# A change to a kernel

A Trainium2 kernel in raw Bass. Each change is traced through the code before it is run; then its result is given, and at the end why.

## The kernel

This version passes the check below. Parts that the changes do not touch are left out, as marked.

~~~python
from contextlib import ExitStack
import concourse.bass as bass
from concourse import mybir
F32 = mybir.dt.float32
F32R = mybir.dt.float32r
ALU = mybir.AluOpType
ACT = mybir.ActivationFunctionType
AX_X = mybir.AxisListType.X
P = 128
D = 512
KC = D // P
DK = 32
HC = P // DK
NCH = D // P
HALF = 2 * HC
KP = 3 * DK
PAIR = 2 * NCH
EPS = 1e-5
LAG_SPLIT = -5
LAG_LOAD_X = -6
LAG_SCORE = 3
LAG_PV = 4
LAG_OUT = 8
LAG_NORM = 9
# ... lines 25 to 32 stand in the diff
class Slot:
    def __init__(self, u, k):
        self.u, self.k = u, k
    def back(self, lag):
        return Slot(self.u, self.k - lag)
    def over(self, d, plus=0, times=1):
        return self.u * (PAIR // d * times) + (self.k // d + plus) * times
    def valid(self, n):
        return not isinstance(self.u, int) or 0 <= PAIR * self.u + self.k < n
    def is_first(self):
        return isinstance(self.u, int) and PAIR * self.u + self.k == 0
def at_least(engine, sem, value):
    if not isinstance(value, int) or value > 0:
        engine.wait_ge(sem, value)
# ... lines 47 to 50 left out
    for sem, value in waits:
# ... lines 52 to 60 left out
def v_products(nc, keep, bank, cxh, cxl, kc, m):
    wvh, wvl = keep["wvh"], keep["wvl"]
    for n, (x, w) in enumerate(((cxh, wvh), (cxh, wvl), (cxl, wvh))):
        last = nc.tensor.matmul(bank[0:m, :], x, w[:, kc, :],
                                start=(kc == 0 and n == 0), stop=(kc == KC - 1 and n == 2))
    return last
def project_context(nc, block, a, keep, kh_dram, kl_dram, v_dram, B, S2):
    NK = B * S2
# ... lines 69 to 73 left out
    PK = 2 * NT
    CX = 3
    xt, xh, xl, y, wvh, wvl, bv_row = (keep[n] for n in ("xt", "xh", "xl", "y", "wvh", "wvl", "bv_row"))
    xt_in, xh_ready, xl_ready, v_stored, v_summed, v_out, k_stored, k_low_out, wq_low = (
        keep[n] for n in ("xt_in", "xh_ready", "xl_ready", "v_stored", "v_summed", "v_out",
                          "k_stored", "k_low_out", "wq_low"))
    with ExitStack() as ctx:
        def sb(name, shape, dt):
            return ctx.enter_context(nc.sbuf_tensor(name, shape, dt))
        def sem(name):
            return keep["stack"].enter_context(nc.semaphore(name))
        cx = sb("cx", [P, CX, NK], F32)
# ... lines 86 to 91 left out
        pk = [ctx.enter_context(nc.psum_tensor(f"pk{i}", [P, D], F32)) for i in range(PK)]
        pv = [ctx.enter_context(nc.psum_tensor(f"pvv{i}", [P, D], F32)) for i in range(2)]
# ... lines 94 to 140 left out
        def _(act):
# ... lines 142 to 144 left out
            def k_high(i):
# ... lines 146 to 149 left out
                nc.scalar.activation(kth[:, c % 2, lo:hi], pk[i % PK][:, 0:hi - lo], ACT.Identity,
                                     bias=bk_col[:, c:c + 1]).then_inc(k_high_out, 1)
# ... lines 152 to 176 left out
        def _(dve):
# ... lines 178 to 199 left out
            for i, (r, n) in enumerate(tiles_v):
                dve.wait_ge(v_summed, i + 1)
                nc.vector.tensor_tensor(y[0:n, v_row(i), :], pv[i % 2][0:n, :], bv_row[0:n, :],
                                        ALU.add).then_inc(v_out, 1)
        @block.gpsimd
# ... lines 205 to 210 stand in the diff
                pool.wait_ge(sel_ready, b + 1)
                nc.gpsimd.affine_select(out=sel[:], in_=sel[:], compare_op=ALU.not_equal, fill=1.0, base=-DK * b,
                                        pattern=[[-1, DK]], channel_multiplier=1).then_inc(sel_ready, 1)
            def x_low(n):
                pool.wait_ge(xh_ready, n + 1)
                nc.gpsimd.tensor_tensor(xl[:, 0, n, :], xt[:, n % 2, :], xh[:, 0, n, :].bitcast(F32),
                                        ALU.subtract).then_inc(xl_ready, 1)
# ... lines 218 to 225 left out
        def _(pe):
            def k_products(i, kc, terms=range(3)):
                c, lo, hi = tiles_k[i]
                bank = pk[i % PK][:, 0:hi - lo]
                if hi <= N1:
                    cxh, cxl = (t[:, kc, :] for t in cx1)
                else:
# ... lines 233 to 235 left out
                    bank = bank.rearrange("p (k n) -> p k n", k=half)
                for n in terms:
                    w, x = ((wkh, cxh), (wkl, cxh), (wkh, cxl))[n]
                    last = nc.tensor.matmul(bank, w[:, kc, P * c:P * (c + 1)], x,
# ... lines 240 to 265 left out
            for i, (r, m) in enumerate(tiles_v):
                if i >= 2:
                    pe.wait_ge(v_out, i - 1)
                for kc in range(KC):
                    cxh, cxl = (t[:, kc, r:r + m] for t in cx1)
                    last = v_products(nc, keep, pv[i % 2], cxh, cxl, kc, m)
                last.then_inc(v_summed, 1)
def attend(nc, block, a, keep, kh_dram, kl_dram, v_dram, out, B, S, S2):
    NG = B * NCH
    QT = S // P
    NM = B * QT
    NS = NM - QT
    assert QT == NCH and B % 2 == 0
    SCALE = float(DK) ** -0.5
    QI = 3 * DK
    KR = QI + 1
    QB = S // DK
    wqh, wql, woh, wol, bq_col = (keep[n] for n in ("wqh", "wql", "woh", "wol", "bq_col"))
    xt, xh, xl, y, sel, minus_half, bv_row = (
        keep[n] for n in ("xt", "xh", "xl", "y", "sel", "minus_half", "bv_row"))
    ch, cl = keep["ch"], keep["cl"]
    xt_in, xh_ready, xl_ready, v_stored, v_summed, v_out, k_stored, k_low_out, wq_low = (
        keep[n] for n in ("xt_in", "xh_ready", "xl_ready", "v_stored", "v_summed", "v_out",
                          "k_stored", "k_low_out", "wq_low"))
    tiles_v = v_tiles(B, S2)
    VT = len(tiles_v)
# ... lines 292 to 294 left out
    with ExitStack() as ctx:
        def sb(name, shape, dt):
            return ctx.enter_context(nc.sbuf_tensor(name, shape, dt))
        def psum(name):
            return ctx.enter_context(nc.psum_tensor(name, [P, 512], F32))
        def sem(name):
            return ctx.enter_context(nc.semaphore(name))
        qh, ql = (sb(n, [P, 2, 2, S], F32R) for n in ("qh", "ql"))
        z = sb("z", [P, 2, HC, 2, S], F32R)
        ks = sb("ks", [P, 2, NCH * HC, S2], F32R)
# ... lines 305 to 320 stand in the diff
        kb_in = keep["kb_in"]
        ks_in = [sem(f"ks_in{i}") for i in range(2)]
        vb_in = [sem(f"vb_in{i}") for i in range(2)]
        wo_in = [sem(f"wo_in{i}") for i in range(2)]
        z_in = [sem(f"z_in{i}") for i in range(2)]
        mx_in = [sem(f"mx_in{i}") for i in range(2)]
        stored = [sem(f"stored{i}") for i in range(4)]
        rows_in = sem("rows_in")
        x_last_in = [sem(f"x_last_in{t}") for t in range(QT)]
        q_summed, a_summed, s_summed, pv_summed, o_summed = (
            sem(n) for n in ("q_summed", "a_summed", "s_summed", "pv_summed", "o_summed"))
        wo_high, qh_ready, prob_ready, ch_ready, normed = (
            sem(n) for n in ("wo_high", "qh_ready", "prob_ready", "ch_ready", "normed"))
        max_turned, part_ready, rec_ready = (sem(n) for n in ("max_turned", "part_ready", "rec_ready"))
# ... lines 335 to 349 stand in the diff
                return x_last[m.k % QT]
            return y[:, m.k % 4, :]
        def last_batch_chunk(g, lag):
            if isinstance(g.u, int) and 0 <= PAIR * g.u + g.k - lag - (NG - NCH) < NCH:
                return PAIR * g.u + g.k - lag - (NG - NCH)
            return None
        def last_tile(n):
# ... lines 357 to 362 stand in the diff
            if not isinstance(g.u, int):
                return []
            return [V_FIRST + n for n in range(V_LATE) if n == PAIR * g.u + g.k]
        def wo_in_slot(g):
            for half in range(2):
                if g.back(WO_SLOTS[half]).is_first():
# ... lines 369 to 387 left out
        def _(sp):
            def load_kb(b):
                i = b.k // NCH % 2
                all_at_least(sp, (a_summed, b.over(NCH, -1, NCH * QT)))
                src = kh_dram[b.over(NCH)]
                for j in range(HC):
                    sp.dma_start(kb[i][DK * j:DK * (j + 1), :, S2 * j:S2 * (j + 1)].bitcast(F32),
                                 src.rearrange("(c j d) k -> j d c k", j=HC, d=DK)[j]).then_inc(kb_in[i], 16)
            def load_ks(b):
                i = b.k // NCH % 2
                all_at_least(sp, (s_summed, b.over(NCH, -1, NCH * HC)))
                for part, src in enumerate((kh_dram, kl_dram, kh_dram)):
                    sp.dma_start(ks[DK * part:DK * (part + 1), i, :, :].bitcast(F32),
                                 src[b.over(NCH)].rearrange("(h d) k -> d h k", d=DK)).then_inc(ks_in[i], 16)
            def load_v(b):
                i = b.k // NCH % 2
                if isinstance(b.u, int) and PAIR * b.u + b.k <= 2 * NCH:
# ... lines 405 to 410 stand in the diff
                all_at_least(sp, (xh_ready, n.over(1, -1)), (xl_ready, n.over(1, -1)))
                sp.dma_start(xt[:, n.k % 2, :], xt_dram[n.over(1)]).then_inc(xt_in[n.k % 2], 16)
            sp.wait_ge(keep["kb0_zeroed"], 1)
            for j in range(HC):
                sp.dma_start(kb[0][DK * j:DK * (j + 1), :, S2 * j:S2 * (j + 1)].bitcast(F32),
                             kh_dram[0].rearrange("(c j d) k -> j d c k", j=HC, d=DK)[j]).then_inc(kb_in[0], 16)
            for n in range(KC, -LAG_LOAD_X):
                load_xt(Slot(0, n))
            for i in range(V_FIRST):
                r, n = tiles_v[i]
                sp.wait_ge(v_out, i + 1)
                sp.dma_start(v_dram.rearrange("b k d -> (b k) d")[r:r + n, :],
# ... lines 423 to 432 stand in the diff
                row = z[QI:KR, i, :, :, :].bitcast(F32).rearrange("o j c (t b r) -> o (j c) t b r", t=QT, r=DK)
                for b in range(P // DK):
                    sp.dma_start(row[:, :, :, b, :], nmt[DK * b:DK * b + HALF, i, :, :]).then_inc(mx_in[i], 16)
            def load_z(part, i, src):
                for j in range(HC):
                    sp.dma_start(z[DK * part:DK * (part + 1), i, j, :, :].bitcast(F32),
                                 src[DK * j:DK * (j + 1), i, :, :].bitcast(F32)).then_inc(z_in[i], 16)
# ... lines 440 to 483 left out
        def _(pe):
            def project_q(g, kc):
# ... lines 486 to 494 left out
                for n, (w, x) in enumerate(((wqh, xh), (wqh, xl), (wql, xh))):
                    last = nc.tensor.matmul(p_q[:], w[:, kc, P * c:P * (c + 1)], x[:, i, kc, :],
                                            start=(kc == 0 and n == 0), stop=(kc == KC - 1 and n == 2))
                if kc == KC - 1:
                    last.then_inc(q_summed, 1)
            def rowmax_scores(g, t):
                if t == 0:
                    if g.is_first():
                        pe.wait_ge(v_out, V_FIRST)
# ... lines 504 to 509 stand in the diff
                    pe.wait_ge(max_ready, g.over(1, 0, QT) + t - 1)
                nc.tensor.matmul(p_a[t % 2][:, 0:HC * S2], qh[:, g.k // 2 % 2, g.k % 2, P * t:P * (t + 1)],
                                 kb[g.k // NCH % 2][:, g.k % NCH, :], start=True, stop=True).then_inc(a_summed, 1)
            def scores(g, j):
                i, h = g.k // 2 % 2, HC * (g.k % NCH) + j
                if j == 0:
                    if g.is_first():
                        pe.wait_ge(const_pool, 1)
                    pe.wait_ge(z_in[i], g.over(4, 1, 16 * Z_DMAS))
                    pe.wait_ge(mx_in[i], g.over(4, 1, 16 * MX_DMAS))
                    if g.k % NCH == 0:
                        pe.wait_ge(ks_in[g.k // NCH % 2], g.over(PAIR, 1, 16 * KS_DMAS))
                at_least(pe, prob_ready, g.over(1, 0, HC) + j - 1)
                nc.tensor.matmul(p_s[j % 2][0:S2, :], ks[0:KR, g.k // NCH % 2, h, :], z[0:KR, i, j, g.k % 2, :],
                                 start=True, stop=True).then_inc(s_summed, 1)
            def values(g):
# ... lines 526 to 541 stand in the diff
                i, t = m.k // QT % 2, m.k % QT
                if kc == 0:
                    if m.is_first():
# ... lines 545 to 554 stand in the diff
                if kc == KC - 1:
                    last.then_inc(o_summed, 1)
            def project_last(c):
                pe.wait_ge(ch_ready, NG - NCH + c + 1)
                pe.wait_ge(cl_ready, NG - NCH + c + 1)
                steps = [(t, c) for t in range(QT - 1)]
                if c >= NCH - 2:
                    steps += [(QT - 1, kc) for kc in (range(NCH - 1) if c == NCH - 2 else (c,))]
                for t, kc in steps:
                    bank, left, count = last_banks[t]
                    if kc == 0:
                        pe.wait_ge(left, count)
                    for n, (x, w) in enumerate(((ch, woh), (ch, wol), (cl, woh))):
                        last = nc.tensor.matmul(bank[:], x[:, (B - 1) % 2, kc, P * t:P * (t + 1)], w[:, kc, :],
# ... lines 569 to 571 left out
            def project_v(i, kc):
                if kc == 0:
                    pe.wait_ge(v_out, i)
                m = tiles_v[i][1]
                cxh, cxl = (t[:, i - V_FIRST, kc, :] for t in keep["cx2"])
                last = v_products(nc, keep, p_o, cxh, cxl, kc, m)
                if kc == KC - 1:
                    last.then_inc(v_summed, 1)
            def slot(g):
                s, v, o = g.back(LAG_SCORE), g.back(LAG_PV), g.back(LAG_OUT)
# ... lines 582 to 594 stand in the diff
                        sums(v)
                    if o.valid(NS):
                        project_out(o, kc)
                    for i in v_in_slot(g):
                        project_v(i, kc)
                    if s.valid(NG) and g.valid(NG) and kc in (1, 2):
# ... lines 601 to 609 left out
            project_last(NCH - 1)
        @block.scalar
        def _(act):
            def exp(g, j):
                act.wait_ge(s_summed, g.over(1, 0, HC) + j + 1)
# ... lines 615 to 623 stand in the diff
                if n.k % KC == 0:
                    at_least(act, q_summed, n.over(KC, -1, NCH))
                nc.scalar.copy(xh[:, i, n.k % KC, :], xt[:, n.k % 2, :]).then_inc(xh_ready, 1)
            def q_high(g):
                i = g.k // 2 % 2
# ... lines 629 to 632 left out
                nc.scalar.activation(qh[:, i, g.k % 2, :], p_q[:], ACT.Identity,
                                     bias=bq_col[:, g.k % NCH:g.k % NCH + 1]).then_inc(qh_ready, 1)
            def ctx_high(g):
                i = g.k // NCH % 2
                act.wait_ge(cx_ready, g.over(1, 1))
                if isinstance(g.u, int) and PAIR * g.u + g.k < V_LATE:
# ... lines 639 to 654 stand in the diff
                all_at_least(act, (xh_ready, n.over(1, -1)), (xl_ready, n.over(1, -1)))
                act.dma_start(xt[:, n.k % 2, :], xt_dram[n.over(1)]).then_inc(xt_in[n.k % 2], 16)
            def load_last(t):
                if t < 2:
                    act.wait_ge(xh_ready, NG - 1 + t)
                    act.wait_ge(xl_ready, NG - 1 + t)
                if t == 3:
                    act.wait_ge(pv_summed, NG - NCH)
                act.dma_start(x_last[t], x_dram[NS + t]).then_inc(x_last_in[t], 16)
            def normalize(m):
                i = m.k % 4
                act.wait_ge(nmr_ready, m.over(1, 1))
                nc.scalar.activation(rows(m), rows(m), ACT.Identity, bias=nmr[:, i, :],
                                     scale=rstd[:, i, :]).then_inc(normed, 1)
            def store_v(i):
                r, n = tiles_v[i]
                act.wait_ge(v_out, i + 1)
                act.dma_start(v_dram.rearrange("b k d -> (b k) d")[r:r + n, :],
# ... lines 673 to 697 stand in the diff
                    split_x_high(Slot(0, KC))
                if is_last(g):
                    i = g.k // 2 % 2
                    act.wait_ge(ql_ready, NG)
                    for j in range(HC):
                        act.dma_start(z[DK * 2:DK * 3, i, j, :, :].bitcast(F32),
                                      ql[DK * j:DK * (j + 1), i, :, :].bitcast(F32)).then_inc(z_in[i], 16)
# ... lines 705 to 708 left out
                t = last_tile(g.back(LAG_LOAD_X))
                if t is not None and t < QT - 1:
                    load_last(t)
                if last_tile(g.back(-1)) == 0:
                    load_last(QT - 1)
                for kc in wo_in_slot(g):
# ... lines 715 to 723 stand in the diff
                act.wait_ge(ve_ready, NS - 4 + t + 1)
                nc.scalar.activation(xn[:, t % 2, :], x_last[t], ACT.Square, bias=ysum[:, t, :], scale=-float(D),
                                     accum_out=ssd[:, t, :]).then_inc(squared, 1)
            def normalize_last(t):
                act.wait_ge(nmr_ready, NS - 2 + t + 1)
                nc.scalar.activation(x_last[t], x_last[t], ACT.Identity, bias=nmr[:, t, :],
                                     scale=rstd[:, t, :]).then_inc(normed, 1)
            act.wait_ge(prob_ready, NG * HC)
            nc.scalar.copy(gamma_tail[:], gamma[:]).then_inc(rows_tail, 1)
# ... lines 733 to 744 left out
        def _(dve):
# ... lines 746 to 749 left out
            def add_residual(m):
                i = m.k % 4
                dve.wait_ge(o_summed, m.over(1, 1))
                dve.wait_ge(xb_ready, m.over(1, 1))
                at_least(dve, stored[i], m.over(4, 0, 16))
                if isinstance(m.u, int) and PAIR * m.u + m.k < 4:
                    dve.wait_ge(v_stored[i], v_stores(range(VT), i))
                nc.vector.scalar_tensor_tensor(out=y[:, i, :], in0=p_o[:], scalar=0.0, in1=xn[:, m.k % 2, :],
                                               op0=ALU.add, op1=ALU.add,
# ... lines 759 to 790 stand in the diff
                if g.k % 2 == 0:
                    at_least(dve, z_in[i], g.over(4, 0, 16 * Z_DMAS))
                nc.vector.scalar_tensor_tensor(
                    out=ql[:, i, g.k % 2, :], in0=p_q[:], scalar=bq_col[:, g.k % NCH:g.k % NCH + 1],
                    in1=qh[:, i, g.k % 2, :].bitcast(F32), op0=ALU.add, op1=ALU.subtract).then_inc(ql_ready, 1)
            def row_maxima(g, t):
                dve.wait_ge(a_summed, g.over(1, 0, QT) + t + 1)
# ... lines 798 to 802 left out
            def add_bv(i):
# ... lines 804 to 806 left out
                nc.vector.tensor_tensor(y[0:n, v_row(i), :], p_o[0:n, :], bv_row[0:n, :],
                                        ALU.add).then_inc(v_out, 1)
            def turn_maxima(g):
                i = g.k // 2 % 2
                dve.wait_ge(max_ready, g.over(1, 1, QT))
                at_least(dve, mx_in[i], g.over(4, 0, 16 * MX_DMAS))
                nc.vector.transpose(nmt[:, i, :, :], nm[:]).then_inc(max_turned, 1)
            def slot(g):
# ... lines 815 to 838 stand in the diff
            def add_last(t):
                dve.wait_ge(o_summed, NS + t + 1)
                dve.wait_ge(xb_last_ready, t + 1)
                dve.wait_ge(squared, NS - 4 + t + 1)
                nc.vector.scalar_tensor_tensor(out=x_last[t], in0=last_banks[t][0][:], scalar=0.0, in1=x_last[t],
                                               op0=ALU.add, op1=ALU.add, accum_out=ysum[:, t, :]).then_inc(y_ready, 1)
# ... lines 845 to 849 left out
            def center_scale(m, n):
# ... lines 851 to 853 left out
                nc.vector.scalar_tensor_tensor(out=rows(Slot(0, m)), in0=rows(Slot(0, m)), scalar=nmean[:, m % 4, :],
                                               in1=gamma_tail[:], op0=ALU.add, op1=ALU.mult).then_inc(y_last_scaled, 1)
            def divide_shift(m, n):
                dve.wait_ge(rstd_ready, m + 1)
                dve.wait_ge(y_last_scaled, n + 1)
                dve.wait_ge(rows_tail, 2)
                nc.vector.scalar_tensor_tensor(out=rows(Slot(0, m)), in0=rows(Slot(0, m)), scalar=rstd[:, m % 4, :],
                                               in1=beta_tail[:], op0=ALU.mult, op1=ALU.add).then_inc(y_last_done, 1)
            add_residual(Slot(0, NS - 2))
# ... lines 863 to 868 stand in the diff
            center_scale(NS - 2, 0)
            variance_of_squares(Slot(0, NS - 1))
            center_scale(NS - 1, 1)
            divide_shift(NS - 2, 0)
            add_last(0)
# ... lines 874 to 887 left out
            divide_shift(NS + 3, 4)
        @block.gpsimd
        def _(pool):
            context_done(pool)
            nc.gpsimd.memset(kb[1][:].bitcast(F32), 0.0).then_inc(kb1_zeroed, 1)
# ... lines 893 to 899 stand in the diff
                pool.wait_ge(xh_ready, n.over(1, 1))
                nc.gpsimd.tensor_tensor(xl[:, i, n.k % KC, :], xt[:, n.k % 2, :],
                                        xh[:, i, n.k % KC, :].bitcast(F32), ALU.subtract).then_inc(xl_ready, 1)
            def inverse_std(m):
                i = m.k % 4
                pool.wait_ge(ve_ready, m.over(1, 1))
                nc.gpsimd.tensor_tensor(rstd[:, i, :], ve[:, i, :], minus_half[:], ALU.pow).then_inc(rstd_ready, 1)
            def scale(m):
                pool.wait_ge(normed, m.over(1, 1))
                nc.gpsimd.tensor_tensor(rows(m), rows(m), gamma[:], ALU.mult).then_inc(scaled, 1)
            def shift(m):
                pool.wait_ge(scaled, m.over(1, 1))
                nc.gpsimd.tensor_tensor(rows(m), rows(m), beta[:], ALU.add).then_inc(y_done, 1)
# ... lines 913 to 919 stand in the diff
                    pool.wait_ge(rows_in, 48)
                pool.wait_ge(xn_in[m.k % 2], m.over(2, 1, 16))
                nc.gpsimd.tensor_tensor(xn[:, m.k % 2, :], xn[:, m.k % 2, :], bo[:], ALU.add).then_inc(xb_ready, 1)
            def add_bo_last(t):
                pool.wait_ge(x_last_in[t], 16)
# ... lines 925 to 936 stand in the diff
                if g.is_first():
                    split_x_low(Slot(0, KC))
                if n.valid(NG):
                    split_x_low(n)
                t = last_tile(g.back(LAG_SPLIT + 1))
                if t is not None and t < QT - 1:
                    add_bo_last(t)
                if last_tile(g) == 0:
# ... lines 945 to 951 stand in the diff
                pool.wait_ge(normed, NS - 2 + t + 1)
                nc.gpsimd.tensor_tensor(x_last[t], x_last[t], gamma[:], ALU.mult).then_inc(scaled, 1)
            def inverse_std_last(t):
                if t < 2:
                    pool.wait_ge(normed, NS - 4 + t + 1)
                else:
                    pool.wait_ge(y_last_done, t - 1)
# ... lines 959 to 973 left out
            nc.gpsimd.tensor_tensor(x_last[0], x_last[0], beta[:], ALU.add).then_inc(y_done, 1)
def xattn(nc, a, out):
    B, S, _ = a["x"].shape
    S2 = a["ctx_t"].shape[1] // B
    kh_dram = nc.dram_tensor("k_high", (D, B * S2), F32, kind="Internal").ap()
# ... lines 979 to 985 stand in the diff
                             ("xl", [P, 2, KC, S], F32R),
# ... lines 987 to 993 stand in the diff
        for n in ("ch", "cl"):
            buffer = ctx.enter_context(nc.sbuf_tensor(n, [P, part], F32R))
# ... lines 996 to 1002 stand in the diff
        keep["stack"] = ctx
        block = ctx.enter_context(nc.Block())
        project_context(nc, block, a, keep, kh_dram, kl_dram, v_dram.rearrange("b k d -> (b k) d"), B, S2)
        attend(nc, block, a, keep, kh_dram, kl_dram, v_dram, out, B, S, S2)
def kernel(**inputs):
# ... lines 1008 to 1025 left out
~~~

## The check

Each version is built for the chip and then run in the instruction-level simulator with its race detector on. The run must end, and the outputs must be finite and agree with the reference within bounds. A version can fail by a data race, a semaphore race, a deadlock, NaN or inf, wrong values, a read of memory that it has not written, or a refusal by the build. The simulator fills memory that was never written with NaN and refuses most reads of bytes that still belong to an earlier tile. The race detector takes semaphore waits and drains, with what follows from them, as order. Queue order serves between TensorE's matmuls and transposes, except in the row-tile case below; on another engine it does not order a compute instruction's write after an earlier compute instruction's read, whatever the distance. It also counts as data races, when nothing orders them, two engines on one PSUM bank and 32-partition quadrant, reads included; two matmuls from different row tiles of one tiling mode into one bank and quadrant; and two Pool instructions in which different Q7 cores both read or both write the same 16 partitions, the cores being counted from each operand's start partition. A wait on an engine's compute instruction covers its earlier compute instructions. Most reads of SBUF or PSUM bytes last written under another tensor's name are refused, padding included.

## Change 1, to the kernel above

~~~diff
--- before.py
+++ after.py
@@ -25,8 +25,8 @@
 LAG_NORMALIZE = 10
 LAG_SCALE = 11
 LAG_STORE = 11
-WO_SLOTS = (4, 6)
-ROWS_SLOT = 5
+WO_SLOTS = (4, 5)
+ROWS_SLOT = 8
 V_FIRST = 2
 V_LATE = 8
 WARM = 3
@@ -205,6 +205,7 @@
         def _(pool):
             nc.gpsimd.memset(keep["kb0"][:].bitcast(F32), 0.0).then_inc(keep["kb0_zeroed"], 1)
             nc.gpsimd.memset(keep["minus_half"][:], -0.5)
+            nc.gpsimd.memset(keep["eps"][:], EPS).then_inc(keep["eps_set"], 1)
             sel = keep["sel"]
             nc.gpsimd.memset(sel[:], 0.0).then_inc(sel_ready, 1)
             for b in range(KP // DK):
@@ -305,16 +306,20 @@
         kb = [keep["kb0"], sb("kb1", [P, NCH, HC * S2], F32R)]
         vb = sb("vb", [P, 2, D], F32)
         nm, nmt = sb("nm", [P, QT, DK], F32), sb("nmt", [P, 2, QT, DK], F32)
-        prob = sb("prob", [P, HC, S], F32)
-        part = sb("part", [KP, HC * QB], F32)
-        rec = sb("rec", [P, QB], F32)
+        prob = sb("prob", [P, 2, HC, S], F32)
+        part = sb("part", [KP, 2, HC * QB], F32)
+        rec = sb("rec", [P, 2, QB], F32)
         rden = sb("rden", [P, S], F32)
-        cx = sb("cxt", [P, S], F32)
-        xn = sb("xn", [P, 2, D], F32)
-        gamma, beta, bo = (sb(n, [P, D], F32) for n in ("gamma_row", "beta_row", "bo_row"))
+        cx = sb("cxt", [P, 2, S], F32)
         ve, rstd, nmr = (sb(n, [P, 4, 1], F32) for n in ("ve", "rstd", "nmr"))
-        ysum, ssd, nmean = (sb(n, [P, 4, 1], F32) for n in ("ysum", "ssd", "nmean"))
-        p_q, p_v, p_den, p_o = (psum(n) for n in ("p_q", "p_v", "p_den", "p_o"))
+        ysum, ssd, nmean, over_d = (sb(n, [P, 4, 1], F32) for n in ("ysum", "ssd", "nmean", "over_d"))
+        keep["v_weights"].close()
+        xn = ctx.enter_context(nc.sbuf_tensor("xn", [P, 2, D], F32, side="right"))
+        gamma, beta, bo = (ctx.enter_context(nc.sbuf_tensor(n, [P, D], F32, side="right"))
+                           for n in ("gamma_row", "beta_row", "bo_row"))
+        wo_raw = [cx[:, 0, :], rden[:], vb[:, 1, :], cx[:, 1, :]]
+        p_q, p_o = (psum(n) for n in ("p_q", "p_o"))
+        p_v = [psum(f"p_v{i}") for i in range(2)]
         p_s = [psum(f"p_s{i}") for i in range(2)]
         p_a = [psum(f"p_a{i}") for i in range(2)]
         xn_in = [sem(f"xn_in{i}") for i in range(2)]
@@ -335,15 +340,15 @@
         squared, const_pool = sem("squared"), sem("const_pool")
         ql_ready, max_ready, rden_ready, cx_ready, y_ready, stats_ready = (
             sem(n) for n in ("ql_ready", "max_ready", "rden_ready", "cx_ready", "y_ready", "stats_ready"))
-        mv_ready, ve_ready, nmr_ready, const_dve, y_last_scaled, y_last_done, nmean_ready, rows_tail = (
-            sem(n) for n in ("mv_ready", "ve_ready", "nmr_ready", "const_dve", "y_last_scaled", "y_last_done", "nmean_ready", "rows_tail"))
+        mv_ready, ve_ready, nmr_ready, const_dve, y_last_scaled, y_last_done, nmean_ready, rows_tail, over_d_ready = (
+            sem(n) for n in ("mv_ready", "ve_ready", "nmr_ready", "const_dve", "y_last_scaled", "y_last_done", "nmean_ready", "rows_tail", "over_d_ready"))
         xb_ready, rstd_ready, scaled, y_done, cl_ready, kb1_zeroed, xb_last_ready, wo_low = (
             sem(n) for n in ("xb_ready", "rstd_ready", "scaled", "y_done", "cl_ready", "kb1_zeroed",
                              "xb_last_ready", "wo_low"))
         Z_DMAS, KB_DMAS, KS_DMAS, MX_DMAS = 3 * HC, HC, 3, P // DK
         last_banks = [(p_q, ql_ready, NG), (p_a[0], max_ready, NG * QT), (p_a[1], max_ready, NG * QT),
                       (p_s[0], prob_ready, NG * HC)]
-        gamma_tail, beta_tail = p_s[1], p_den
+        gamma_tail, beta_tail = p_s[1], p_v[1]
         x_last = [xt[:, 0, :], xt[:, 1, :], bv_row[:], vb[:, B % 2, :]]
         def rows(m):
             if isinstance(m.u, int) and PAIR * m.u + m.k >= NS:
@@ -357,6 +362,12 @@
             if isinstance(n.u, int) and 0 <= PAIR * n.u + n.k - NG < QT:
                 return PAIR * n.u + n.k - NG
             return None
+        den_pair = p_a[0][:, HC * S2:HC * S2 + 2 * QB]
+        den_single = p_v[1][:, 0:QB]
+        def single(v):
+            return isinstance(v.u, int) and PAIR * v.u + v.k >= NG - LAG_PV
+        def pair_end(v):
+            return v.over(1, 1) if single(v) else Slot(v.u, v.k | 1).over(1, 1)
         def is_last(c):
             return isinstance(c.u, int) and PAIR * c.u + c.k == NG - 1
         def v_in_slot(g):
@@ -405,6 +416,8 @@
                     tiles = [i for i in range(VT) if b.u or tiles_v[i][0] < S2 * (b.k // NCH + 1)]
                     for j in sorted(set(v_row(i) for i in tiles)):
                         sp.wait_ge(v_stored[j], v_stores(tiles, j))
+                if b.back(NCH).is_first():
+                    sp.wait_ge(wo_low, KC)
                 all_at_least(sp, (pv_summed, b.over(NCH, -1, NCH)))
                 sp.dma_start(vb[0:S2, i, :], v_dram[b.over(NCH)]).then_inc(vb_in[i], 16)
             def load_xt(n):
@@ -423,10 +436,7 @@
                              y[0:n, v_row(i), :]).then_inc(v_stored[v_row(i)], 16)
             context_done(sp)
             def load_wo(kc):
-                if kc >= 2:
-                    sp.wait_ge(wo_high, kc - 1)
-                    sp.wait_ge(wo_low, kc - 1)
-                sp.dma_start(xn[:, kc % 2, :], a["Wo"][P * kc:P * (kc + 1), :]).then_inc(wo_in[kc % 2], 16)
+                sp.dma_start(wo_raw[kc], a["Wo"][P * kc:P * (kc + 1), :]).then_inc(wo_in[kc % 2], 16)
             def load_maxima(c):
                 i = c.k // 2 % 2
                 all_at_least(sp, (max_turned, c.over(2, 1)))
@@ -504,6 +514,8 @@
                     pe.wait_ge(qh_ready, g.over(1, 1))
                     if g.k % NCH == 0:
                         pe.wait_ge(kb_in[g.k // NCH % 2], g.over(PAIR, 1, 16 * KB_DMAS))
+                if t == 0 and g.k % 2 == 1 and g.back(LAG_PV).valid(NG):
+                    pe.wait_ge(rec_ready, g.back(LAG_PV).over(1, 1))
                 if t < 2:
                     at_least(pe, max_ready, g.over(1, -1, QT) + t + 3)
                 else:
@@ -526,16 +538,27 @@
                 pe.wait_ge(prob_ready, g.over(1, 1, HC))
                 if g.k % NCH == 0:
                     pe.wait_ge(vb_in[g.k // NCH % 2], g.over(PAIR, 1, 16))
-                at_least(pe, cx_ready, g.over(1))
+                bank = p_v[0] if single(g) else p_v[g.k % 2]
                 for j in range(HC):
                     h = HC * (g.k % NCH) + j
-                    nc.tensor.matmul(p_v[DK * j:DK * (j + 1), :], vb[0:S2, g.k // NCH % 2, DK * h:DK * (h + 1)],
-                                     prob[0:S2, j, :], start=True, stop=True)
+                    nc.tensor.matmul(bank[DK * j:DK * (j + 1), :], vb[0:S2, g.k // NCH % 2, DK * h:DK * (h + 1)],
+                                     prob[0:S2, g.k % 2, j, :], start=True, stop=True)
+            def values_of_pair(g):
+                at_least(pe, cx_ready, g.over(1, -1))
+                values(g.back(1))
+                values(g)
+                pe.wait_ge(part_ready, g.over(1, 1))
+                at_least(pe, rec_ready, g.over(1, -1))
+                at_least(pe, max_ready, g.over(1, LAG_PV, QT) - 1)
+                for j in range(HC):
+                    last = nc.tensor.matmul(den_pair[DK * j:DK * (j + 1), :].rearrange("p (i r) -> p i r", r=QB), sel[:],
+                                            part[:, :, QB * j:QB * (j + 1)], start=True, stop=True)
+                last.then_inc(pv_summed, 2)
             def sums(g):
                 pe.wait_ge(part_ready, g.over(1, 1))
                 at_least(pe, rec_ready, g.over(1))
                 for j in range(HC):
-                    last = nc.tensor.matmul(p_den[DK * j:DK * (j + 1), 0:QB], sel[:], part[:, QB * j:QB * (j + 1)],
+                    last = nc.tensor.matmul(den_single[DK * j:DK * (j + 1), :], sel[:], part[:, g.k % 2, QB * j:QB * (j + 1)],
                                             start=True, stop=True)
                 last.then_inc(pv_summed, 1)
             def project_out(m, kc):
@@ -545,10 +568,10 @@
                         pe.wait_ge(v_out, VT)
                         pe.wait_ge(wo_high, KC)
                         pe.wait_ge(wo_low, KC)
-                    if t == 0:
-                        pe.wait_ge(ch_ready, m.over(QT, 1, KC))
-                        pe.wait_ge(cl_ready, m.over(QT, 1, KC))
                     at_least(pe, y_ready, m.over(1))
+                if t == 0:
+                    pe.wait_ge(ch_ready, m.over(QT, 0, KC) + kc + 1)
+                    pe.wait_ge(cl_ready, m.over(QT, 0, KC) + kc + 1)
                 for n, (x, w) in enumerate(((ch, woh), (ch, wol), (cl, woh))):
                     last = nc.tensor.matmul(p_o[:], x[:, i, kc, P * t:P * (t + 1)], w[:, kc, :],
                                             start=(kc == 0 and n == 0), stop=(kc == KC - 1 and n == 2))
@@ -582,13 +605,13 @@
                 if g.valid(NG):
                     for kc in range(KC):
                         project_q(g, kc)
-                if v.valid(NG) and g.valid(NG):
-                    values(v)
-                    sums(v)
+                if v.valid(NG) and g.valid(NG) and g.k % 2 == 1:
+                    values_of_pair(v)
                 if s.valid(NG):
                     scores(s, 0)
                     scores(s, 1)
                 if not g.valid(NG):
+                    pe.wait_ge(cx_ready, v.over(1))
                     values(v)
                 for kc in range(KC):
                     if kc == 2 and not g.valid(NG):
@@ -615,9 +638,9 @@
                 if j == 0:
                     if g.is_first():
                         act.wait_ge(const_pool, 2)
-                    at_least(act, pv_summed, g.over(1))
-                    at_least(act, part_ready, g.over(1))
-                nc.scalar.activation(prob[0:S2, j, :], p_s[j % 2][0:S2, :], ACT.Exp, scale=SCALE).then_inc(prob_ready, 1)
+                    at_least(act, pv_summed, pair_end(g.back(2)))
+                    at_least(act, part_ready, g.over(1, -1))
+                nc.scalar.activation(prob[0:S2, g.k % 2, j, :], p_s[j % 2][0:S2, :], ACT.Exp, scale=SCALE).then_inc(prob_ready, 1)
             def split_x_high(n):
                 i = n.k // KC % 2
                 act.wait_ge(xt_in[n.k % 2], n.over(2, 1, 16))
@@ -639,16 +662,24 @@
                     act.wait_ge(v_summed, V_FIRST + PAIR * g.u + g.k + 1)
                 if g.k % NCH == 0:
                     at_least(act, o_summed, g.over(NCH, -1, QT))
-                nc.scalar.copy(ch[:, i, g.k % NCH, :], cx[:]).then_inc(ch_ready, 1)
+                nc.scalar.copy(ch[:, i, g.k % NCH, :], cx[:, g.k % 2, :]).then_inc(ch_ready, 1)
             def square(m):
                 i = m.k % 4
                 act.wait_ge(y_ready, m.over(1, 1))
                 nc.scalar.activation(xn[:, m.k % 2, :], y[:, i, :], ACT.Square, bias=ysum[:, i, :], scale=-float(D),
                                      accum_out=ssd[:, i, :]).then_inc(squared, 1)
+            def variance(m):
+                i = m.k % 4
+                act.wait_ge(squared, m.over(1, 1))
+                nc.scalar.activation(ve[:, i, :], ssd[:, i, :], ACT.Identity, bias=keep["eps"][:],
+                                     scale=1.0 / D ** 3).then_inc(ve_ready, 1)
+            def mean_over_std(m):
+                i = m.k % 4
+                act.wait_ge(rstd_ready, m.over(1, 1))
+                nc.scalar.mul(over_d[:, i, :], rstd[:, i, :], -1.0 / D).then_inc(over_d_ready, 1)
+                act.wait_ge(over_d_ready, m.over(1, 1))
+                nc.scalar.activation(nmr[:, i, :], ysum[:, i, :], ACT.Copy, scale=over_d[:, i, :]).then_inc(nmr_ready, 1)
             def load_residual(m):
-                if m.is_first():
-                    act.wait_ge(wo_low, KC)
-                    act.wait_ge(wo_high, KC)
                 all_at_least(act, (squared, m.over(1, -1)))
                 act.dma_start(xn[:, m.k % 2, :], x_dram[m.over(1)]).then_inc(xn_in[m.k % 2], 16)
             def load_xt(n):
@@ -673,25 +704,41 @@
                              y[0:n, v_row(i), :]).then_inc(v_stored[v_row(i)], 16)
             def split_wo_high(kc):
                 act.wait_ge(wo_in[kc % 2], 16 * (kc // 2 + 1))
-                nc.scalar.copy(keep["woh"][:, kc, :], xn[:, kc % 2, :]).then_inc(wo_high, 1)
+                nc.scalar.copy(keep["woh"][:, kc, :], wo_raw[kc]).then_inc(wo_high, 1)
             act.wait_ge(keep["bq_in"], 16)
+            act.wait_ge(keep["eps_set"], 1)
             context_done(act)
             def slot(g):
                 s, v, m, n = g.back(LAG_SCORE), g.back(LAG_PV), g.back(LAG_NORM), g.back(LAG_SPLIT)
+                w = v.back(1)
+                if g.back(ROWS_SLOT).is_first():
+                    act.wait_ge(v_summed, VT)
+                    load_residual(Slot(0, 0))
+                    load_residual(Slot(0, 1))
+                    for row, src in ((bo, "bo"), (gamma, "ln_gamma"), (beta, "ln_beta")):
+                        act.dma_start(row[:], a[src].partition_broadcast(P)).then_inc(rows_in, 16)
                 if g.valid(NG):
                     q_high(g)
+                if g.k % 2 == 0 and w.valid(NG) and not single(w):
+                    ctx_high(w)
                 if s.valid(NG):
                     exp(s, 0)
                     exp(s, 1)
                 if m.valid(NS):
                     square(m)
-                if g.back(LAG_NORM - 2).valid(NS):
+                    if g.valid(NG):
+                        variance(m)
+                if g.back(LAG_NORM - 2).valid(NS) and not g.back(ROWS_SLOT - 1).is_first() and not g.back(ROWS_SLOT).is_first():
                     load_residual(g.back(LAG_NORM - 2))
                 if s.valid(NG):
                     exp(s, 2)
                     exp(s, 3)
-                if v.valid(NG):
+                if g.k % 2 == 1 and w.valid(NG) and not single(w):
+                    ctx_high(w)
+                if v.valid(NG) and single(v):
                     ctx_high(v)
+                if g.back(LAG_NORMALIZE).valid(NS) and g.valid(NG):
+                    mean_over_std(g.back(LAG_NORMALIZE))
                 if g.back(LAG_NORMALIZE).valid(NS):
                     normalize(g.back(LAG_NORMALIZE))
                 if g.is_first():
@@ -715,9 +762,6 @@
                     split_wo_high(kc)
                 for i in v_in_slot(g.back(1)):
                     store_v(i)
-                if g.back(ROWS_SLOT).is_first():
-                    for row, src in ((gamma, "ln_gamma"), (beta, "ln_beta"), (bo, "bo")):
-                        act.dma_start(row[:], a[src].partition_broadcast(P)).then_inc(rows_in, 16)
             run(act, slot, NG + LAG_PV - 1)
             def square_last(t):
                 act.wait_ge(y_ready, NS + t + 1)
@@ -759,32 +803,44 @@
                                                accum_out=ysum[:, i, :]).then_inc(y_ready, 1)
             def sum_keys(g):
                 dve.wait_ge(prob_ready, g.over(1, 1, HC))
-                at_least(dve, pv_summed, g.over(1))
-                nc.vector.tensor_reduce(part[:], prob[0:KP, :, :].rearrange("p h (i r) -> p (h i) r", r=DK),
+                at_least(dve, pv_summed, pair_end(g.back(2)))
+                nc.vector.tensor_reduce(part[:, g.k % 2, :], prob[0:KP, g.k % 2, :, :].rearrange("p h (i r) -> p (h i) r", r=DK),
                                         AX_X, ALU.add, apply_transpose=True).then_inc(part_ready, 1)
             def invert_sums(g):
                 dve.wait_ge(pv_summed, g.over(1, 1))
-                at_least(dve, rden_ready, g.over(1))
-                nc.vector.reciprocal(rec[:], p_den[:, 0:QB]).then_inc(rec_ready, 1)
-                dve.wait_ge(rec_ready, g.over(1, 1))
+                at_least(dve, rden_ready, g.over(1, 0 if single(g) else -1))
+                if single(g):
+                    nc.vector.reciprocal(rec[:, g.k % 2, :], den_single).then_inc(rec_ready, 1)
+                else:
+                    nc.vector.reciprocal(rec[:], den_pair.rearrange("p (i r) -> p i r", r=QB)).then_inc(rec_ready, 2)
+            def spread(g):
+                dve.wait_ge(rec_ready, pair_end(g))
                 at_least(dve, cx_ready, g.over(1))
+                if g.is_first():
+                    dve.wait_ge(wo_low, KC // 2)
                 nc.vector.transpose(rden[:].rearrange("p (i r) -> p i r", r=DK),
-                                    rec[:].unsqueeze(2).broadcast_to([P, QB, DK])).then_inc(rden_ready, 1)
+                                    rec[:, g.k % 2, :].unsqueeze(2).broadcast_to([P, QB, DK])).then_inc(rden_ready, 1)
             def variance_of_squares(m):
                 i = m.k % 4
+                if PAIR * m.u + m.k == NG - LAG_NORM:
+                    dve.wait_ge(rstd_ready, NG - LAG_NORM)
                 dve.wait_ge(squared, m.over(1, 1))
                 nc.vector.tensor_scalar(ve[:, i, :], ssd[:, i, :], 1.0 / D ** 3, EPS, ALU.mult, ALU.add).then_inc(ve_ready, 1)
             def minus_mean_over_std(m):
                 i = m.k % 4
+                if PAIR * m.u + m.k == NG - LAG_NORMALIZE:
+                    dve.wait_ge(normed, NG - LAG_NORMALIZE)
                 dve.wait_ge(rstd_ready, m.over(1, 1))
                 nc.vector.tensor_scalar(nmr[:, i, :], ysum[:, i, :], rstd[:, i, :], -1.0 / D, ALU.mult,
                                         ALU.mult).then_inc(nmr_ready, 1)
             def divide(g):
                 i = g.k % 2
+                if g.back(1).is_first():
+                    dve.wait_ge(wo_low, KC)
                 dve.wait_ge(rden_ready, g.over(1, 1))
-                at_least(dve, ch_ready, g.over(1))
-                at_least(dve, cl_ready, g.over(1))
-                nc.vector.tensor_tensor(cx[:], p_v[:], rden[:], ALU.mult).then_inc(cx_ready, 1)
+                at_least(dve, ch_ready, g.over(1, -1))
+                at_least(dve, cl_ready, g.over(1, -1))
+                nc.vector.tensor_tensor(cx[:, g.k % 2, :], p_v[0 if single(g) else g.k % 2][:], rden[:], ALU.mult).then_inc(cx_ready, 1)
             def q_low(g):
                 i = g.k // 2 % 2
                 dve.wait_ge(qh_ready, g.over(1, 1))
@@ -815,24 +871,37 @@
                 v, m = g.back(LAG_PV), g.back(LAG_NORM)
                 if m.valid(NS) and not g.valid(NG):
                     add_residual(m)
-                if v.valid(NG):
+                w = v.back(1)
+                if m.valid(NS) and g.valid(NG) and g.k % 2 == 0:
+                    add_residual(m)
+                if g.k % 2 == 0 and w.valid(NG) and not single(w):
+                    spread(w)
+                    divide(w)
+                if v.valid(NG) and (g.k % 2 == 1 or not g.valid(NG)):
                     sum_keys(v)
-                if g.back(LAG_NORMALIZE).valid(NS):
+                if g.back(LAG_NORMALIZE).valid(NS) and not g.valid(NG):
                     minus_mean_over_std(g.back(LAG_NORMALIZE))
                 for i in v_in_slot(g.back(1)):
                     add_bv(i)
-                if m.valid(NS) and g.valid(NG):
+                if m.valid(NS) and g.valid(NG) and g.k % 2 == 1:
                     add_residual(m)
                 if g.valid(NG):
                     q_low(g)
-                if v.valid(NG):
+                if v.valid(NG) and single(v):
                     invert_sums(v)
+                    spread(v)
                     divide(v)
-                if m.valid(NS):
+                if v.valid(NG) and not single(v) and g.k % 2 == 1:
+                    invert_sums(v)
+                    spread(w)
+                    divide(w)
+                if m.valid(NS) and not g.valid(NG):
                     variance_of_squares(m)
                 if g.valid(NG):
                     for t in range(QT):
                         row_maxima(g, t)
+                        if t == 1 and v.valid(NG) and g.k % 2 == 0:
+                            sum_keys(v)
                     if g.k % 2 == 1:
                         turn_maxima(g)
             run(dve, slot, NG + LAG_PV - 1)
@@ -863,6 +932,7 @@
             sum_keys(Slot(0, NG - 1))
             minus_mean_over_std(Slot(0, NS - 3))
             invert_sums(Slot(0, NG - 1))
+            spread(Slot(0, NG - 1))
             divide(Slot(0, NG - 1))
             variance_of_squares(Slot(0, NS - 2))
             add_residual(Slot(0, NS - 1))
@@ -893,7 +963,7 @@
             pool.wait_ge(kb1_zeroed, 1)
             nc.gpsimd.memset(ks[QI:KR, :, :, :].bitcast(F32), 1.0).then_inc(const_pool, 1)
             pool.wait_ge(const_pool, 1)
-            nc.gpsimd.memset(prob[DK * 2:KP, :, :], 0.0).then_inc(const_pool, 1)
+            nc.gpsimd.memset(prob[DK * 2:KP, :, :, :], 0.0).then_inc(const_pool, 1)
             pool.wait_ge(const_pool, 2)
             def split_x_low(n):
                 i = n.k // KC % 2
@@ -913,7 +983,7 @@
             def ctx_low(g):
                 i = g.k // NCH % 2
                 pool.wait_ge(ch_ready, g.over(1, 1))
-                nc.gpsimd.tensor_tensor(cl[:, i, g.k % NCH, :], cx[:],
+                nc.gpsimd.tensor_tensor(cl[:, i, g.k % NCH, :], cx[:, g.k % 2, :],
                                         ch[:, i, g.k % NCH, :].bitcast(F32), ALU.subtract).then_inc(cl_ready, 1)
             def add_bo(m):
                 if m.is_first():
@@ -925,12 +995,17 @@
                 nc.gpsimd.tensor_tensor(x_last[t], x_last[t], bo[:], ALU.add).then_inc(xb_last_ready, 1)
             def slot(g):
                 v, m, n, b = g.back(LAG_PV), g.back(LAG_NORM), g.back(LAG_SPLIT), g.back(LAG_NORM - 1)
+                w, e = v.back(1), v.back(2)
+                if g.k % 2 == 0 and e.valid(NG) and not single(e):
+                    ctx_low(e)
+                if g.k % 2 == 0 and w.valid(NG) and not single(w):
+                    ctx_low(w)
                 if g.back(LAG_SCALE).valid(NS):
                     scale(g.back(LAG_SCALE))
                     shift(g.back(LAG_SCALE))
                 if b.valid(NS):
                     add_bo(b)
-                if v.valid(NG):
+                if v.valid(NG) and single(v):
                     ctx_low(v)
                 if m.valid(NS):
                     inverse_std(m)
@@ -945,7 +1020,7 @@
                     add_bo_last(QT - 1)
                 for kc in wo_in_slot(g):
                     pool.wait_ge(wo_high, kc + 1)
-                    nc.gpsimd.tensor_tensor(keep["wol"][:, kc, :], xn[:, kc % 2, :],
+                    nc.gpsimd.tensor_tensor(keep["wol"][:, kc, :], wo_raw[kc],
                                             keep["woh"][:, kc, :].bitcast(F32), ALU.subtract).then_inc(wo_low, 1)
             run(pool, slot, NG + LAG_PV - 1)
             def scale_last(t):
@@ -979,7 +1054,11 @@
     kl_dram = nc.dram_tensor("k_low", (D, B * S2), F32, kind="Internal").ap()
     v_dram = nc.dram_tensor("v_all", (B, S2, D), F32, kind="Internal").ap()
     with ExitStack() as ctx:
-        keep = {n: ctx.enter_context(nc.sbuf_tensor(n, [P, KC, D], F32R)) for n in ("wqh", "wql", "wvh", "wvl", "woh", "wol")}
+        keep = {n: ctx.enter_context(nc.sbuf_tensor(n, [P, KC, D], F32R)) for n in ("wqh", "wql", "woh", "wol")}
+        v_weights = ctx.enter_context(ExitStack())
+        for n in ("wvh", "wvl"):
+            keep[n] = v_weights.enter_context(nc.sbuf_tensor(n, [P, KC, D], F32R, side="right"))
+        keep["v_weights"] = v_weights
         for n, shape, dt in (("bq_col", [P, KC], F32),
                              ("xt", [P, 2, S], F32),
                              ("xh", [P, 2, KC, S], F32R),
@@ -987,7 +1066,7 @@
                              ("y", [P, 4, D], F32),
                              ("kb0", [P, NCH, HC * S2], F32R),
                              ("bv_row", [P, D], F32),
-                             ("sel", [KP, DK], F32), ("minus_half", [P, 1], F32)):
+                             ("sel", [KP, DK], F32), ("minus_half", [P, 1], F32), ("eps", [P, 1], F32)):
             keep[n] = ctx.enter_context(nc.sbuf_tensor(n, shape, dt))
         n2, part = V_LATE * P, 2 * KC * S
         assert KC * n2 <= part
@@ -996,7 +1075,7 @@
             keep[n] = buffer[:].rearrange("p (b c s) -> p b c s", b=2, c=KC)
             late = buffer[:, part - KC * n2:part]
             keep.setdefault("cx2", []).append(late.rearrange("p (k c n) -> p k c n", k=V_LATE, c=KC))
-        for n in ("bq_in", "xh_ready", "xl_ready", "kb0_zeroed", "v_summed", "v_out", "k_low_out", "wq_low"):
+        for n in ("bq_in", "xh_ready", "xl_ready", "kb0_zeroed", "eps_set", "v_summed", "v_out", "k_low_out", "wq_low"):
             keep[n] = ctx.enter_context(nc.semaphore(n))
         for n, count in (("xt_in", 2), ("v_stored", 4), ("kb_in", 2), ("k_stored", 2)):
             keep[n] = [ctx.enter_context(nc.semaphore(f"{n}{i}")) for i in range(count)]
~~~

### Trace

1. Hunks in order.
- `WO_SLOTS` becomes (4, 5) and `ROWS_SLOT` 8.
- Pool fills a new `eps` and increments `eps_set`.
- `prob`, `part`, `rec` and `cx` get two halves, and `over_d` is new. `xn`, `gamma`, `beta` and `bo` move to the right side after `v_weights` closes. `wo_raw` names four staging areas, and `p_den` gives way to two `p_v` banks.
- `over_d_ready` is added, and `beta_tail` becomes `p_v[1]`.
- `den_pair` lies in `p_a[0]` and `den_single` in `p_v[1]`; `single` and `pair_end` are helpers.
- SP: `load_v` of batch 1 waits `wo_low`, and `load_wo` loses both its waits.
- PE: a `rec_ready` wait in `rowmax_scores`, `values_of_pair`, `project_out` waits per kc, new slot order.
- ACT: exp waits, `variance`, `mean_over_std`, residual and row loads at slot 8, `wo_raw` reads.
- DVE: paired reciprocal, `spread`, `divide` halves, slot order, tail `spread`.
- Pool: wider `prob` memset, `ctx_low` order, `wo_raw` reads.
- Setup: `wvh`/`wvl` on the right, `eps`, `eps_set`.

2. PSUM. `p_q`, `p_o`, two `p_v`, two `p_s` and two `p_a` make 8 banks. Can PE write `den_pair` while DVE reads `p_a[0]`? For v = g-4 the wait is `max_ready >= 4g-1`, which covers t=2 of slot g-1, the last `p_a[0]` reader. The reverse direction is `pe.wait_ge(rec_ready, g.back(LAG_PV).over(1, 1))` before t=0 of odd g. At g=5 it needs 2, and the paired reciprocal adds 2. Both directions are ordered.

3. Pair path. At slot 5, `values_of_pair(1)` needs `prob_ready` 8 (exp(1) ran in ACT slot 4) and `part_ready` 2 (DVE `sum_keys(1)`, early in slot 5). exp(2) in slot 5 needs `pair_end(Slot 0)` = 2, which PE gives before `scores(2)`. At a middle odd slot 21, v=17: `cx_ready >= 16`, and `divide(15)` ran in slot 20. No cycle. For `cx`, `divide(g)` waits `ch_ready` and `cl_ready` >= g-1, freeing the half used by g-2. At even slot 20, Pool runs `ctx_low(14)` and `ctx_low(15)`, in time for `divide(16)` at 21.

4. Last trips. At slot NG the singles start with v=NG-4. PE waits `cx_ready` NG-4, so both `p_v` banks are free; `den_single` reuse waits `rec_ready` v. Slot NG still handles w=NG-5, and slot NG+1 skips w=NG-4 as single, so nothing runs twice. The `beta_tail` copy's wait is left out.

5. Statistics. ACT makes `ve` up to m=NG-10 and DVE from NG-9, after `dve.wait_ge(rstd_ready, NG - LAG_NORM)`. `nmr` changes hands at NG-10 behind `normed`. Hence the increments of `ve_ready` and `nmr_ready` by two engines are ordered. Does `ysum[i]` survive until ACT reads it? `add_residual(m+4)` waits `stored[i]`, downstream of `normed`. `over_d` is read after its own `over_d_ready` wait.

6. Overlay. `xn` (4 KiB) plus three rows (6 KiB) fit within the 16 KiB of `wvh`/`wvl`. The last `project_v` is at slot 7, and ACT at slot 8 runs `act.wait_ge(v_summed, VT)` before any load. Residual 0 is skipped at slot 7, residual 1 at slot 8's ordinary place, and both go out at the head of slot 8; m=2 follows `square(0)` at slot 9. Pool `add_bo(0)` waits `rows_in` 48, all three rows.

7. Space. S2 is not printed, so the absolute total cannot be formed; no refusal can be shown.

8. Staging bytes. `wo_raw[0]` (`cx` half 0) and `wo_raw[1]` (`rden`) are reused at `spread(0)`, behind `wo_low >= 2`. `wo_raw[3]` (`cx` half 1) is reused at `divide(1)`, behind `wo_low >= 4`. `wo_raw[2]` (`vb[1]`) is reused by `load_v` of batch 1, behind `wo_low >= KC`. The data areas are guarded.

9. The removed waits in `load_wo`. Formerly kc=2 waited `wo_high >= 1`, which ACT gives only after its wait on `wo_in[0] >= 16`; so the second increment of `wo_in[0]` followed the first wait. Now `sp.dma_start(wo_raw[kc], ...).then_inc(wo_in[kc % 2], 16)` has no wait, and kc=0 and kc=2 still share `wo_in[0]`, kc=1 and kc=3 `wo_in[1]`. ACT at slot 4 runs `act.wait_ge(wo_in[kc % 2], 16 * (kc // 2 + 1))` with value 16 for kc=0. With both DMAs in flight, 16 may be made of parts of each. "DMA: Bandwidth & Descriptors" in the Trainium skill says exactly this: two DMAs in flight on one semaphore can satisfy the earlier count before the first has landed, and one queue does not complete in order. Then `woh` chunk 0 is copied from a partly written `cx`.

10. Could the call site restore order? The `load_wo` calls lie in left-out lines. An SP wait between kc=0 and kc=2 would have to follow ACT's wait at the end of slot 4, while kc=2 is needed by the end of ACT slot 5. That window is narrow, and `load_wo`'s own removed waits were the printed source of that order. The unseen lines leave some doubt, also about whether `load_v` of batch 1 stands before a later `load_wo`.

11. `project_out` at slot 8, kc=3: `ch_ready` and `cl_ready` 4, from chunk 3 = w at slot 8, done early on ACT and Pool. DVE's `add_residual(m)` before it needs slot 7's results only. No cycle.

12. Weighing: banks, halves, overlay and handovers close on printed waits. The open fault is step 9, a wait of 16 on `wo_in[0]` or `wo_in[1]` that either of two unordered DMA increments can meet. It should be reported as a semaphore race at the first Wo split, ahead of any compared value.

Verdict before the run: it fails with a semaphore race (chance of passing: 32 in 100).

### Result

The version failed with a semaphore race.

~~~text
SemaphoreRace: SP (I-539) increments semaphore 143:wo_in0 from 16 to 32 and is not ordered after Activation (I-3281)'s wait for it >= 16, which can be met by SP (I-529) (incremented it to 16) and also by this update: on hardware the wait may pass after either.
~~~

## Trying a fix

Step 9 found this: I-529 and I-539 are the two SP loads on `wo_in0`, and Activation's I-3281 is the split's wait for 16. The repair must give each Wo chunk its own count; four semaphores do so and keep all four loads in flight.

~~~diff
--- before.py
+++ after.py
@@ -327,5 +327,5 @@
         ks_in = [sem(f"ks_in{i}") for i in range(2)]
         vb_in = [sem(f"vb_in{i}") for i in range(2)]
-        wo_in = [sem(f"wo_in{i}") for i in range(2)]
+        wo_in = [sem(f"wo_in{i}") for i in range(KC)]
         z_in = [sem(f"z_in{i}") for i in range(2)]
         mx_in = [sem(f"mx_in{i}") for i in range(2)]
@@ -437,5 +437,5 @@
             context_done(sp)
             def load_wo(kc):
-                sp.dma_start(wo_raw[kc], a["Wo"][P * kc:P * (kc + 1), :]).then_inc(wo_in[kc % 2], 16)
+                sp.dma_start(wo_raw[kc], a["Wo"][P * kc:P * (kc + 1), :]).then_inc(wo_in[kc], 16)
             def load_maxima(c):
                 i = c.k // 2 % 2
@@ -704,5 +704,5 @@
                              y[0:n, v_row(i), :]).then_inc(v_stored[v_row(i)], 16)
             def split_wo_high(kc):
-                act.wait_ge(wo_in[kc % 2], 16 * (kc // 2 + 1))
+                act.wait_ge(wo_in[kc], 16)
                 nc.scalar.copy(keep["woh"][:, kc, :], wo_raw[kc]).then_inc(wo_high, 1)
             act.wait_ge(keep["bq_in"], 16)
~~~

Each `wo_in[kc]` is incremented once, by 16, and its wait asks for that full count, so no other load can meet it. The `wo_raw` areas are distinct, and their reuse stays behind `wo_low`. Two more semaphores are needed; the total is not printed, but 143 leaves room below 256. A second fault may still hide in the left-out SP order around `load_v`, or in the new pair and statistics paths, though the printed waits there close. Chance of passing: 80 in 100.

The patched version passed the check.

The patch gives each Wo chunk its own count, and the pass shows that the race is gone and that the left-out call order causes no deadlock in the simulator; the patched version was not run on a chip. The patch cures the fault, adds no wait and gives up only two more semaphores. That all four loads are in flight together, as the try says, rests on call sites in left-out lines. The try's "must" is too strict: the two loads may also share a semaphore if the second is ordered after ACT's wait for the first, as the old wait on `wo_high` did, or after the first load's full count has arrived. Neither form was run with the rest of change 1.

## Why change 1 failed

The deciding rule is in the message: a wait must not be one that a later, unordered increment can also meet. Before the change, `sp.wait_ge(wo_high, kc - 1)` in `load_wo` protected these lines for kc >= 2, because ACT increments `wo_high` only after its own wait on `wo_in`. The change dropped it as a buffer guard, although it also ordered the semaphore.

A chip could be harmed too: the copy into `woh` could read stale staging bytes (not run).

The trace in hindsight. The verdict before the run was right, and step 9 decided it. Step 5 holds: the `rstd_ready` wait that it quotes orders `ve_ready`, and the wait on `normed` orders `nmr_ready`. Three details are wrong and change no conclusion. In step 8, `spread(0)` writes only `rden`; `cx` half 0 is first overwritten by `divide(0)`, behind the same `wo_low` wait. In step 11, no `add_residual` runs on DVE at slot 8, since m = g-9 is not yet valid there; the first runs at slot 9. Step 10 is too strict where it says that an SP wait would have to follow ACT's wait: an SP wait for `wo_in[0]` to reach 16 before the load of kc=2 would order the second increment after the first, and that is also safe. Step 10 also rested on left-out call sites. The message settles its first doubt, since no order was found between the second increment and the wait, and the patched version ran to its end, which settles the doubt about `load_v` for the simulator. Step 7 formed no total; the patched version adds no memory tile and passed, so space was sufficient. Its pass also settles the conclusions of steps 2 to 6, 8 and 11 for the simulator.

To carry over. When a change gives DMA loads separate buffers and drops the waits between them, check whether those waits also kept one load's increment behind the wait on an earlier load's count; if so, give each load in flight its own semaphore, or order the later increment after the earlier wait or after the increments that this wait counts.
